# A change to a kernel

A Trainium2 kernel in Tile for eight cores. Each change is traced through the code before it is run; then its result is given, and at the end why.

## The inputs

From the reference program:

~~~python
kernel_name = 'mk_adj_ffn_d1_adj_r2_d910b6'
~~~

The reference program's inputs, by name, type and shape, before any split over the cores:

~~~text
x: bfloat16 [64, 128, 128]
adj: bfloat16 [64, 128, 128]
L0_gnn_Wv: bfloat16 [128, 128]
L0_gnn_bv: bfloat16 [128]
L0_gnn_Wk: bfloat16 [128, 128]
L0_gnn_bk: bfloat16 [128]
L0_gnn_Wq: bfloat16 [128, 128]
L0_gnn_bq: bfloat16 [128]
L0_gnn_Wo: bfloat16 [128, 128]
L0_gnn_bo: bfloat16 [128]
L0_ffn_Wr: bfloat16 [128, 8]
L0_ffn_br: bfloat16 [8]
L0_ffn_W1: bfloat16 [8, 128, 256]
L0_ffn_b1: bfloat16 [8, 256]
L0_ffn_W2: bfloat16 [8, 256, 128]
L0_ffn_b2: bfloat16 [8, 128]
L0_ffn_gamma: bfloat16 [128]
L0_ffn_beta: bfloat16 [128]
~~~

## The kernel

This version passes the check below. Lines that stand in the diff are not repeated here, as marked.

~~~python
import ml_dtypes
import numpy as np
import concourse.bass as bass
import concourse.tile as tile
from concourse import mybir
from concourse.libnrt import (
    PhysicalAddress,
    get_dma_mask_from_physical,
    logical_to_physical_core_id,
)
F32 = mybir.dt.float32
BF16 = mybir.dt.bfloat16
U32 = mybir.dt.uint32
AF = mybir.ActivationFunctionType
OP = mybir.AluOpType
AX = mybir.AxisListType
ENG = mybir.EngineType
NB = 8
N = 128
D = 128
E = 8
F = 256
NEG = 9000000000000000.0
EPS = 1e-5
# ... lines 25 to 62 stand in the diff
def kernel(tc, ins, outs):
    nc = tc.nc
    out = outs[0]
    with (
        tc.sbuf_pool(name="const", bufs=1) as cst,
# ... lines 68 to 79 stand in the diff
def _body(tc, nc, ins, out, cst, wk, ps, every, recv_rw, cc):
    def ps_tile(shape, dt, tag, bufs, name=None):
        return ps.tile(shape, dt, name=name or tag, tag=tag, bufs=bufs)
    def ld(eng, dst, src):
# ... lines 84 to 97 stand in the diff
    ldx(nc.scalar, 0, 1)
    ld(nc.sync, W["Wq"][:], ins["L0_gnn_Wq"][:, :])
    ld(nc.scalar, W["Wk"][:], ins["L0_gnn_Wk"][:, :])
# ... lines 101 to 123 stand in the diff
    ld(nc.sync, W2[:], ins["L0_ffn_W2"][:, :, :].rearrange("e (c f) d -> f e c d", c=2))
    ld(nc.sync, gam[:], ins["L0_ffn_gamma"][:].unsqueeze(0).broadcast_to([128, D]))
    warm = cst.tile([128, 512], BF16, name="warm")
    identf = cst.tile([128, 128], F32, name="identf")
    onesq = cst.tile([128, 128], F32, name="onesq")
    ident = cst.tile([128, 128], BF16, name="ident")
    negd = [cst.tile([128, 128], BF16, name=f"negd{i}") for i in range(3)]
    invn = cst.tile([128, 128], BF16, name="invn")
    epst = cst.tile([128, 1], F32, name="epst")
    iotap = cst.tile([128, 1], F32, name="iotap")
    mhalf = cst.tile([128, CHUNK], F32, name="mhalf")
    b1 = cst.tile([128, F], BF16, name="b1")
    b2 = cst.tile([128, D], BF16, name="b2")
    id8 = identf[0:8, 0:8].unsqueeze(1).broadcast_to([8, 2, 8])
    idpm = cst.tile([8, 2, 8], F32, name="idpm")
    idhalf = cst.tile([8, 2, 8], F32, name="idhalf")
    yi = cst.tile([32, 32], U32, name="yi")
    dg = cst.tile([128, 2, 8], F32, name="dg")
# ... lines 142 to 147 stand in the diff
        ld(nc.gpsimd, bcol[k][:], ins["L0_gnn_" + k][:].unsqueeze(1))
    nc.vector.memset(invn[:], 1.0 / N)
    nc.vector.memset(epst[:], EPS)
    nc.vector.tensor_copy(ident[:], identf[:])
    rem = float(np.float32(NEG))
    for i in range(3):
        p = float(np.float32(rem).astype(ml_dtypes.bfloat16))
        nc.vector.tensor_scalar(out=negd[i][:], in0=ident[:], scalar1=p, scalar2=None, op0=OP.mult)
        rem -= p
    assert rem == 0.0
    nc.gpsimd.iota(iotap[:], pattern=[[0, 1]], base=0, channel_multiplier=1,
                   allow_small_or_imprecise_dtypes=True)
    nc.gpsimd.memset(mhalf[:], -0.5)
    scr = ps_tile([128, 512], F32, "small", 1)
    def warm_pe(n, cols=384):
        for _ in range(n):
            nc.tensor.matmul(scr[:, 128:128 + cols], lhsT=warm[:, 0:128], rhs=warm[:, 0:cols], start=True, stop=True)
    warm_pe(12)
    def flat(ap):
        return ap.rearrange("p b d -> p (b d)")
    x2 = cst.tile([128, NB, D], BF16, name="x2")
    xn2 = cst.tile([128, NB, D], BF16, name="xn2")
    xn2T = cst.tile([128, NB, D], BF16, name="xn2T")
    xb = cst.tile([128, NB, D], BF16, name="xb")
    mk = cst.tile([128, NB, N], BF16, name="mk")
# ... lines 173 to 190 stand in the diff
                    v[f"st{tag}{j}"] = st
                return emit
            def aggr(j):
                return lambda: nc.vector.bn_aggr(out=v["mv" + tag][:, j, :], in_=v[f"st{tag}{j}"][:])
            def ln():
                nc.scalar.activation(out=new("lv" + tag, [128, 2], F32)[:], in_=v["mv" + tag][:, :, 1], func=AF.Ln,
                                     bias=epst[:])
            def ex():
                nc.scalar.activation(out=new("rs" + tag, [128, 2], F32)[:], in_=v["lv" + tag][:], func=AF.Exp,
                                     scale=-0.5)
            def neg():
                nc.gpsimd.tensor_scalar(out=new("nm" + tag, [128, 2], F32)[:], in0=v["mv" + tag][:, :, 0],
                                        scalar1=-1.0, scalar2=0.0, op0=OP.mult, op1=OP.add)
            def apply(j):
                def emit():
                    d = dst()
                    if on_pool:
                        nc.gpsimd.tensor_scalar(out=d[:, j, :], in0=src()[:, j, :], scalar1=v["nm" + tag][:, j:j + 1],
                                                scalar2=v["rs" + tag][:, j:j + 1], op0=OP.add, op1=OP.mult)
                    else:
                        nc.vector.tensor_scalar(out=d[:, j, :], in0=src()[:, j, :], scalar1=v["mv" + tag][:, j, 0:1],
                                                scalar2=v["rs" + tag][:, j:j + 1], op0=OP.subtract, op1=OP.mult)
                return emit
            for j in range(2):
                op(f"st{tag}{j}", "D", 202, after, stats(j), at=after_ns)
            for j in range(2):
                op(f"ag{tag}{j}", "D", 75, [f"st{tag}{j}"], aggr(j))
            op("ln" + tag, "A", 188, [f"ag{tag}0", f"ag{tag}1"], ln)
            op("ex" + tag, "A", 95, ["ln" + tag], ex)
            deps = ["ex" + tag]
            if on_pool:
                op("ng" + tag, "G", 152, [f"ag{tag}0", f"ag{tag}1"], neg)
                deps.append("ng" + tag)
            for j in range(2):
                op(f"ap{tag}{j}", "G" if on_pool else "D", 421 if on_pool else 223, deps, apply(j))
        def flip(name, src, dst, after, eng):
            def t(j):
                def emit():
                    if j == 0:
                        v[name] = ps_tile([128, 2, 128], BF16, "tp", 2)
                    nc.tensor.transpose(v[name][:, j, :], src()[:, j, :], ident[:])
                return emit
            def evac():
                if eng == "A":
                    nc.scalar.copy(dst(), v[name][:])
                else:
                    nc.vector.tensor_copy(dst(), v[name][:])
            for j in range(2):
                deps = [a.replace("#", str(j)) for a in after] + ([f"{name}0"] if j else [])
                op(f"{name}{j}", "P", 60, deps, t(j), **({"alloc": "tp"} if j == 0 else {}))
            op(name, eng, 264 if eng == "A" else 198, [f"{name}0", f"{name}1"], evac, free="tp")
        norm("1", lambda: xs[c], lambda: v.get("xn") or new("xn", [128, 2, D]), [], c > 0, X_NS[c])
        flip("xT", lambda: v["xn"], lambda: new("xnT", [128, 2, D])[:], ["ap1#"], "D")
        def proj(k):
            def emit():
                v["p" + k] = ps_tile([128, 2, 128], F32, "qkv", 2)
                nc.tensor.matmul(flat(v["p" + k][:]), lhsT=W["W" + k][:], rhs=flat(v["xnT"][:]), start=True, stop=True)
            return emit
        def relu(k):
            def emit():
                t = new(k + "T", [128, 2, 128])
                if k == "k":
                    nc.vector.tensor_scalar(out=flat(t[:]), in0=flat(v["pk"][:]), scalar1=bcol["bk"][:], scalar2=0.0,
                                            op0=OP.add, op1=OP.max)
                else:
                    nc.scalar.activation(out=flat(t[:]), in_=flat(v["p" + k][:]), func=AF.Relu, bias=bcol["b" + k][:])
            return emit
        for k in ("q", "k", "v"):
            op("p" + k, "P", 120, ["xT"], proj(k), alloc="qkv")
            op(k, "D" if k == "k" else "A", 392 if k == "k" else 358, ["p" + k], relu(k), free="qkv")
        if c % 2 == 0:
            def mask():
                g = c // 2
                nc.gpsimd.tensor_scalar(
                    out=mk[:, 4 * g:4 * g + 4, :].rearrange("p b (h q) -> p b h q", h=2),
                    in0=adj[g][:].rearrange("p b (q h) -> p b h q", h=2),
                    scalar1=-1.0, scalar2=1.0, op0=OP.add, op1=OP.mult)
            op("mk", "G", 577, [], mask, at=ADJ_NS[c // 2])
        def masked():
            v["s"] = ps_tile([128, 2, N], F32, "s", 2)
            for i in range(3):
                nc.tensor.matmul(flat(v["s"][:]), lhsT=negd[i][:], rhs=flat(pair(mk, c)), start=(i == 0), stop=False)
        def scores():
            for j in range(2):
                nc.tensor.matmul(v["s"][:, j, :], lhsT=v["qT"][:, j, :], rhs=v["kT"][:, j, :], start=False,
                                 stop=(j == 1))
        def rowmax():
            nc.vector.tensor_reduce(out=new("nmx", [128, 2], F32)[:], in_=v["s"][:], axis=AX.X, op=OP.max, negate=True)
        def expo(j):
            def emit():
                if j == 0:
                    new("pr", [128, 2, N])
                    new("rsum", [128, 2], F32)
                nc.scalar.activation(out=v["pr"][:, j, :], in_=v["s"][:, j, :], func=AF.Exp, bias=v["nmx"][:, j:j + 1],
                                     accum_out=v["rsum"][:, j:j + 1])
            return emit
        op("masked", "P", 330, [f"mk.{c - c % 2}"], masked, alloc="s")
        op("s", "P", 120, ["masked", "q", "k"], scores)
        op("mx", "D", 331, ["s"], rowmax)
# ... lines 290 to 304 stand in the diff
            v["o"] = ps_tile([128, 2, D], F32, "vo", 1)
            for j in range(2):
                nc.tensor.matmul(v["o"][:, j, :], lhsT=v["pT_sb"][:, j, :], rhs=v["vw"][:, j, :], start=True, stop=True)
        def relu_o(j):
            def emit():
                if j == 0:
                    new("ro", [128, 2, D])
                nc.scalar.activation(out=v["ro"][:, j, :], in_=v["o"][:, j, :], func=AF.Relu, scale=v["rinv"][:, j:j + 1])
            return emit
        op("o", "P", 120, ["pT", "vw"], mix, alloc="vo")
# ... lines 315 to 321 stand in the diff
                nc.tensor.matmul(xbar_ps[:, i:i + 1], lhsT=xn2[:, i, :], rhs=invn[:, 0:1], start=True, stop=True)
        op("xm", "P", 100, ["ap20", "ap21"], means)
        flip("x2T", lambda: pair(xn2, c), lambda: pair(xn2T, c), ["ap2#"], "A")
        op("xb", "G", 623, ["x2"],
           lambda: nc.gpsimd.tensor_tensor(out=pair(xb, c), in0=pair(x2, c),
                                           in1=bet[:].unsqueeze(1).broadcast_to([128, 2, D]), op=OP.add))
    for c in range(NCH):
# ... lines 329 to 365 stand in the diff
        why = "max_index over 8 expert scores gives 0..7"
        regs = {}
        def load_regs(q, s):
            _, vals = nc.values_load_multi_w_load_instructions(
                yiT[s:s + 1, 4 * q:4 * q + 4], engines=[ENG.PE], min_val=0, max_val=E - 1,
                skip_runtime_bounds_check_because=why)
            for i, v in enumerate(vals):
                regs[s, 4 * q + i] = v
        nc.vector.tensor_tensor(out=dg[0:8], in0=id8, in1=yi[0:8, 0:2].unsqueeze(2).broadcast_to([8, 2, 8]),
                                op=OP.mult)
# ... lines 376 to 542 stand in the diff
    late("l.b1", 500, lambda: ld(nc.gpsimd, b1[0:8, :], ins["L0_ffn_b1"][:, :]), at=12500)
    late("l.b2", 500, lambda: ld(nc.gpsimd, b2[0:8, :], ins["L0_ffn_b2"][:, :]), at=12500)
    for t, name in ((yi, "yi"), (dg, "dg"), (wd, "wd")):
        late("z." + name, 80, lambda t=t: nc.gpsimd.memset(t[:], 0))
    for s in range(2):
        late(f"k.pm{s}", 157, lambda s=s: nc.gpsimd.tensor_scalar(
            out=idpm[:, s], in0=identf[0:8, 0:8], scalar1=s - 0.5, scalar2=0.0, op0=OP.mult, op1=OP.add))
# ... lines 550 to 556 stand in the diff
    return sum(
        get_dma_mask_from_physical(logical_to_physical_core_id(me + r, node4), dst).bit_count()
        for r in range(1, 8)
    )
~~~

## The check

Each version is built for the chip and then run in the instruction-level simulator with its race detector on. The run must end, and the outputs must be finite and agree with the reference within bounds. A version can fail by a data race, a semaphore race, a deadlock, NaN or inf, wrong values, a read of memory that it has not written, or a refusal by the build. The simulator fills memory that was never written with NaN and refuses most reads of bytes that still belong to an earlier tile. Tile gives a tile its slot at its first write; tiles of one tag take their slots in the order in which the code first writes them, while other ready work may be reordered; a deadlock over slots is found when the kernel is built.

## Change 1, to the kernel above

~~~diff
--- before.py
+++ after.py
@@ -25,38 +25,62 @@
 CHUNK = 2
 NCH = NB // CHUNK
 GROUPS = [list(range(8))]
-X_NS = (3000, 4300, 6300, 7700)
-ADJ_NS = (5300, 8800)
+X_NS = (3020, 4780, 6300, 6300)
+ADJ_NS = (4900, 8400)
 WO_NS = 7000
 class _Plan:
     LAT = {"P": 200, "A": 145, "D": 135, "G": 110}
-    def __init__(self):
-        self.ops = {}
-    def add(self, name, eng, ns, deps, emit, rank, alloc=None, free=None, at=0):
-        self.ops[name] = (eng, ns, deps, emit, rank, alloc, free, at)
-    def run(self, rings):
-        end, busy = {}, {}
-        slots = {t: [0] * n for t, n in rings.items()}
+    def __init__(self, rings, fill=None):
+        self.ops, self.rings, self.fill = {}, rings, fill
+    def add(self, name, eng, ns, deps, emit, alloc=None, free=None, at=0, order=0):
+        self.ops[name] = (eng, ns, deps, emit, alloc, free, at, order)
+    def _tails(self):
+        users = {}
+        for n, o in self.ops.items():
+            for d in o[2]:
+                users.setdefault(d, []).append(n)
+        tails = {}
+        def tail(n):
+            if n not in tails:
+                eng, ns = self.ops[n][:2]
+                tails[n] = ns + max([self.LAT[eng] + tail(u) for u in users.get(n, [])] + [0])
+            return tails[n]
+        for n in self.ops:
+            tail(n)
+        return tails
+    def simulate(self, beta):
+        tails = self._tails()
+        end, busy, order = {}, {}, []
+        slots = {t: [0] * n for t, n in self.rings.items()}
         left = dict(self.ops)
         while left:
             best = None
-            for k, (name, (eng, ns, deps, emit, rank, alloc, free, at)) in enumerate(left.items()):
+            for k, (name, (eng, ns, deps, _, alloc, free, at, pos)) in enumerate(left.items()):
                 if any(d not in end for d in deps) or (alloc and not slots[alloc]):
                     continue
                 t = max([at, busy.get(eng, 0)] + [end[d] + self.LAT[self.ops[d][0]] for d in deps])
                 if alloc:
                     t = max(t, min(slots[alloc]))
-                if best is None or (t, rank, k) < best[0]:
-                    best = ((t, rank, k), name)
-            (t, _, _), name = best
-            eng, ns, deps, emit, rank, alloc, free, at = left.pop(name)
-            emit()
+                key = (t - beta * tails[name] + pos, k)
+                if best is None or key < best[0]:
+                    best = (key, t, name)
+            _, t, name = best
+            eng, ns, _, _, alloc, free, _, _ = left.pop(name)
+            order.append((name, t - busy.get(eng, 0)))
             end[name] = busy[eng] = t + ns
             if alloc:
                 slots[alloc].remove(min(slots[alloc]))
             if free:
                 slots[free].append(t + ns + self.LAT[eng])
-        return max(end.values())
+        return max(end.values()), order
+    def run(self):
+        span, order = min(self.simulate(b / 20) for b in range(0, 21))
+        for name, gap in order:
+            eng, _, _, emit = self.ops[name][:4]
+            if eng == "P" and self.fill:
+                self.fill(gap)
+            emit()
+        return span
 def input_shard_spec():
     ax = ("core_a", "core_b", "hbm")
     return {"x": (ax, None, None), "adj": (ax, None, None)}
@@ -68,12 +92,12 @@
         tc.sbuf_pool(name="work", bufs=2) as wk,
         tc.psum_pool(name="ps", bufs=1) as ps,
     ):
-        every = cst.tile([128, NCH, 8, CHUNK * D], BF16, name="every")
-        recv_rw = cst.tile([64, E], F32, name="recv_rw")
+        every = [cst.tile([128, 8, CHUNK * D], BF16, name=f"every{c}") for c in range(NCH)]
+        recv_rw = cst.tile([64, E + 1], F32, name="recv_rw")
         with tc.collective(
             replica_groups=GROUPS,
-            shared_outs=[every[:], recv_rw[:]],
-            sems=1 + 2 * NCH,
+            shared_outs=[e[:] for e in every] + [recv_rw[:]],
+            sems=1 + NCH,
         ) as cc:
             with tc.manual_schedule(engines={ENG.PE, ENG.Activation, ENG.DVE, ENG.Pool, ENG.SP}):
                 _body(tc, nc, ins, out, cst, wk, ps, every, recv_rw, cc)
@@ -84,14 +108,15 @@
         eng.dma_start(out=dst, in_=src)
     gam = cst.tile([128, D], BF16, name="gam")
     bet = cst.tile([128, D], BF16, name="bet")
-    xs = [cst.tile([128, 2, D], BF16, name=f"xs{c}") for c in range(NCH)]
+    xq = [cst.tile([128, n, D], BF16, name=f"xs{i}") for i, n in enumerate((2, 2, 4))]
+    xs = [xq[0][:], xq[1][:], xq[2][:, 0:2], xq[2][:, 2:4]]
     adj = [cst.tile([128, 4, N], BF16, name=f"adj{g}") for g in range(2)]
     W = {k: cst.tile([128, 128], BF16, name=k) for k in ("Wq", "Wk", "Wv", "Wo")}
     bcol = {k: cst.tile([128, 1], BF16, name=k) for k in ("bq", "bk", "bv")}
     def tokens(ap, b, n, h):
         return ap[b:b + n].rearrange("b (q h) d -> h q b d", h=2)[h]
-    def ldx(eng, c, h):
-        ld(eng, xs[c][h * 64:(h + 1) * 64], tokens(ins["x"], 2 * c, 2, h))
+    def ldx(eng, i, h):
+        ld(eng, xq[i][h * 64:(h + 1) * 64], tokens(ins["x"], 2 * i, (2, 2, 4)[i], h))
     def ldadj(eng, g, h):
         ld(eng, adj[g][h * 64:(h + 1) * 64], tokens(ins["adj"], 4 * g, 4, h))
     ldx(nc.sync, 0, 0)
@@ -101,23 +126,19 @@
     nc.scalar.preload_act_table_set("natural_log_exp_and_others")
     ldx(nc.sync, 1, 0)
     ldx(nc.sync, 1, 1)
-    ldadj(nc.sync, 0, 0)
-    ldadj(nc.sync, 0, 1)
     ld(nc.sync, W["Wv"][:], ins["L0_gnn_Wv"][:, :])
-    for h in range(2):
-        ldx(nc.sync, 2, h)
+    ldx(nc.sync, 2, 0)
+    ldx(nc.sync, 2, 1)
     ld(nc.sync, W["Wo"][:], ins["L0_gnn_Wo"][:, :])
     bo128 = cst.tile([128, D], BF16, name="bo128")
     ld(nc.sync, bo128[:], ins["L0_gnn_bo"][:].unsqueeze(0).broadcast_to([128, D]))
-    for h in range(2):
-        ldx(nc.sync, 3, h)
     ldadj(nc.sync, 1, 0)
     ldadj(nc.sync, 1, 1)
     ld(nc.sync, bet[:], ins["L0_ffn_beta"][:].unsqueeze(0).broadcast_to([128, D]))
     Wr16 = cst.tile([128, E], BF16, name="Wr16")
     ld(nc.sync, Wr16[:], ins["L0_ffn_Wr"][:, :])
-    br16 = cst.tile([8, E], BF16, name="br16")
-    ld(nc.sync, br16[:], ins["L0_ffn_br"][:].unsqueeze(0).broadcast_to([8, E]))
+    br16 = cst.tile([128, E], BF16, name="br16")
+    ld(nc.sync, br16[:], ins["L0_ffn_br"][:].unsqueeze(0).broadcast_to([128, E]))
     W1 = cst.tile([128, E, F], BF16, name="W1")
     ld(nc.sync, W1[:], ins["L0_ffn_W1"][:, :, :].rearrange("e d f -> d e f"))
     W2 = cst.tile([128, E, 2, D], BF16, name="W2")
@@ -142,6 +163,8 @@
     wd = cst.tile([128, 2, 8], F32, name="wd")
     nc.vector.memset(warm[:], 0.0)
     nc.vector.memset(onesq[:], 1.0)
+    ldadj(nc.gpsimd, 0, 0)
+    ldadj(nc.gpsimd, 0, 1)
     nc.gpsimd.affine_select(out=identf[:], in_=onesq[:], pattern=[[-1, 128]], base=0,
                             channel_multiplier=1, compare_op=OP.is_equal, fill=0.0)
     for k in ("bq", "bk", "bv"):
@@ -173,18 +196,21 @@
     xbar_ps = scr[:, 0:NB]
     def pair(t, c):
         return t[:, 2 * c:2 * c + 2]
-    plan = _Plan()
+    def fill_pe(gap):
+        if 170 < gap < 4000:
+            warm_pe(int((gap - 60) / 110), 128)
+    plan = _Plan({"tp": 2, "qkv": 2, "s": 2, "vo": 1}, fill_pe)
     def add_pair(c):
         v = {}
         def new(name, shape, dt=BF16):
             v[name] = wk.tile(shape, dt, name=name, bufs=4)
             return v[name]
         def op(name, eng, ns, deps, emit, **kw):
-            plan.add(f"{name}.{c}", eng, ns, [d if "." in d else f"{d}.{c}" for d in deps], emit, rank=c, **kw)
+            plan.add(f"{name}.{c}", eng, ns, [d if "." in d else f"{d}.{c}" for d in deps], emit, order=400 * c, **kw)
         def norm(tag, src, dst, after, on_pool, after_ns=0):
             def stats(j):
                 def emit():
-                    if j == 0:
+                    if "mv" + tag not in v:
                         new("mv" + tag, [128, 2, 2], F32)
                     st = wk.tile([128, 6], F32, name="st" + tag, bufs=4)
                     nc.vector.bn_stats(out=st[:], in_=src()[:, j, :])
@@ -290,15 +316,15 @@
         op("e0", "A", 344, ["mx"], expo(0))
         op("e1", "A", 344, ["mx", "e0"], expo(1), free="s")
         def values():
-            v["vw_ps"] = ps_tile([128, 2, D], F32, "vo", 1)
+            v["vw_ps"] = ps_tile([128, 2, D], F32, "qkv", 2)
             nc.tensor.matmul(flat(v["vw_ps"][:]), lhsT=invn[:], rhs=bo128[:].unsqueeze(1).broadcast_to([128, 2, D]),
                              start=True, stop=False)
             for j in range(2):
                 nc.tensor.matmul(v["vw_ps"][:, j, :], lhsT=v["vT"][:, j, :], rhs=W["Wo"][:], start=False,
                                  stop=(j == 1))
-        op("vp", "P", 230, ["v"], values, alloc="vo", at=WO_NS)
+        op("vp", "P", 230, ["v"], values, alloc="qkv", at=WO_NS)
         op("vw", "A", 264, ["vp"], lambda: nc.scalar.copy(flat(new("vw", [128, 2, D])[:]), flat(v["vw_ps"][:])),
-           free="vo")
+           free="qkv")
         flip("pT", lambda: v["pr"], lambda: new("pT_sb", [128, 2, N])[:], ["e#"], "D")
         op("ri", "D", 81, ["e1"], lambda: nc.vector.reciprocal(new("rinv", [128, 2], F32)[:], v["rsum"][:]))
         def mix():
@@ -315,7 +341,7 @@
         op("ro0", "A", 251, ["o", "ri"], relu_o(0))
         op("ro1", "A", 251, ["o", "ri", "ro0"], relu_o(1), free="vo")
         op("x2", "D", 202, ["ro0", "ro1"],
-           lambda: nc.vector.tensor_tensor(out=pair(x2, c), in0=v["ro"][:], in1=xs[c][:], op=OP.add))
+           lambda: nc.vector.tensor_tensor(out=pair(x2, c), in0=v["ro"][:], in1=xs[c], op=OP.add))
         norm("2", lambda: pair(x2, c), lambda: pair(xn2, c), ["x2"], False)
         def means():
             for i in (2 * c, 2 * c + 1):
@@ -329,37 +355,37 @@
         add_pair(c)
     def _route_and_ffn():
         xbar = cst.tile([128, NB], F32, name="xbar")
-        nc.vector.tensor_copy(xbar[:], xbar_ps[:])
         lg_ps = ps_tile([8, E], F32, "vo", 1)
-        nc.tensor.matmul(lg_ps[:], lhsT=xbar[:], rhs=Wr[:], start=True, stop=True)
-        lg = wk.tile([8, E], F32, name="lg")
-        nc.vector.tensor_tensor(out=lg[:], in0=lg_ps[:], in1=br16[:], op=OP.add)
+        nc.tensor.matmul(lg_ps[:], lhsT=inv8[:], rhs=br[:], start=True, stop=False)
+        nc.vector.tensor_copy(xbar[:], xbar_ps)
+        nc.tensor.matmul(lg_ps[:], lhsT=xbar[:], rhs=Wr[:], start=False, stop=True)
         nm = wk.tile([8, 1], F32, name="nm")
-        nc.vector.tensor_reduce(out=nm[:], in_=lg[:], axis=AX.X, op=OP.max, negate=True)
-        ex = wk.tile([8, E], F32, name="ex")
-        sx = wk.tile([8, 1], F32, name="sx")
-        nc.scalar.activation(out=ex[:], in_=lg[:], func=AF.Exp, bias=nm[:], accum_out=sx[:])
+        nc.vector.tensor_reduce(out=nm[:], in_=lg_ps[:], axis=AX.X, op=OP.max, negate=True)
+        ex = cst.tile([8, E + 1], F32, name="ex")
+        nc.scalar.activation(out=ex[:, 0:E], in_=lg_ps[:], func=AF.Exp, bias=nm[:], accum_out=ex[:, E:E + 1])
         nc.scalar.preload_act_table_set("gelu_and_others")
+        inc = cc.remote_dma_broadcast_einops(recv_rw[:], ex[:], remote_sem=cc.sems[0],
+                                             repeat="R p f -> S (R p) f")
+        warm_pe(9, 256)
+        cap = 1280.0 / 128.0
         rx = wk.tile([8, 1], F32, name="rx")
-        nc.vector.reciprocal(rx[:], sx[:])
-        rw = cst.tile([8, E], F32, name="rw")
-        nc.vector.tensor_scalar(out=rw[:], in0=ex[:], scalar1=rx[:], scalar2=None, op0=OP.mult)
-        inc = cc.remote_dma_broadcast_einops(recv_rw[:], rw[:], remote_sem=cc.sems[0],
-                                             repeat="R p f -> S (R p) f")
-        warm_pe(6)
-        cap = 1280.0 / 128.0
+        nc.vector.reciprocal(rx[:], ex[:, E:E + 1])
         rwc = cst.tile([8, E], F32, name="rwc")
-        nc.vector.tensor_scalar(out=rwc[:], in0=rw[:], scalar1=cap, scalar2=None, op0=OP.mult)
+        nc.vector.tensor_scalar(out=rwc[:], in0=ex[:, 0:E], scalar1=rx[:], scalar2=cap, op0=OP.mult, op1=OP.mult)
         cc.wait_inc(cc.sems[0], inc, acquire=[recv_rw[:]])
+        rr = wk.tile([64, 1], F32, name="rr")
+        nc.vector.reciprocal(rr[:], recv_rw[:, E:E + 1])
         ld_ps = ps_tile([8, E], F32, "vo", 1)
-        nc.tensor.matmul(ld_ps[:], lhsT=onesq[0:64, 0:8], rhs=recv_rw[:], start=True, stop=True)
-        warm_pe(3)
+        nc.tensor.matmul(ld_ps[:], lhsT=rr[:].broadcast_to([64, 8]), rhs=recv_rw[:, 0:E], start=True, stop=True)
+        warm_pe(5, 256)
         rl = wk.tile([8, E], F32, name="rl")
         nc.vector.reciprocal(rl[:], ld_ps[:])
         y = wk.tile([8, E], F32, name="y")
         nc.vector.scalar_tensor_tensor(out=y[:], in0=rl[:], scalar=1.0 / cap, in1=rwc[:], op0=OP.min, op1=OP.mult)
         ym = wk.tile([8, 8], F32, name="ym")
         nc.vector.max(out=ym[:], in_=y[:])
+        nym = wk.tile([8, 1], F32, name="nym")
+        nc.gpsimd.tensor_scalar(out=nym[:], in0=ym[:, 0:1], scalar1=-0.5, scalar2=0.0, op0=OP.mult, op1=OP.add)
         nc.vector.max_index(out=yi[0:8, 0:8], in_max=ym[:], in_values=y[:])
         yiT = cst.tile([32, 32], U32, name="yiT")
         nc.vector.transpose(yiT[:], yi[:])
@@ -376,167 +402,197 @@
         ix_ps = ps_tile([128, 2, 8], F32, "vo", 1)
         load_regs(0, 0)
         nc.tensor.matmul(ix_ps[:], lhsT=onesq[:], rhs=dg[:], start=True, stop=True)
-        load_regs(0, 1)
-        nym = wk.tile([8, 1], F32, name="nym")
-        nc.vector.tensor_scalar(out=nym[:], in0=ym[:, 0:1], scalar1=-0.5, scalar2=None, op0=OP.mult)
         th = wk.tile([8, E], F32, name="th")
         nc.scalar.activation(out=th[:], in_=ym[:], func=AF.Tanh, bias=nym[:], scale=0.5)
         dn = wk.tile([8, E], F32, name="dn")
         nc.vector.tensor_scalar(out=dn[:], in0=th[:], scalar1=-1.0, scalar2=1.0, op0=OP.mult, op1=OP.add)
         nc.vector.reciprocal(dn[:], dn[:])
         es = wk.tile([8, E], F32, name="es")
-        nc.vector.scalar_tensor_tensor(out=es[:], in0=th[:], scalar=1.0, in1=dn[:], op0=OP.add, op1=OP.mult)
+        ssum = wk.tile([8, 1], F32, name="ssum")
+        nc.vector.scalar_tensor_tensor(out=es[:], in0=th[:], scalar=1.0, in1=dn[:], op0=OP.add, op1=OP.mult,
+                                       accum_out=ssum[:])
         ohb = cst.tile([128, 2, 8], BF16, name="ohb")
         nc.vector.tensor_scalar(out=ohb[:], in0=ix_ps[:], scalar1=iotap[:], scalar2=None, op0=OP.is_equal)
-        ssum = wk.tile([8, 1], F32, name="ssum")
-        nc.vector.tensor_reduce(out=ssum[:], in_=es[:], axis=AX.X, op=OP.add)
+        sinv = wk.tile([8, 1], F32, name="sinv")
+        nc.vector.reciprocal(sinv[:], ssum[:])
         dp = wk.tile([8, 1], F32, name="dp")
         nc.vector.tensor_scalar(out=dp[:], in0=es[:, 1:2], scalar1=es[:, 0:1], scalar2=0.5, op0=OP.subtract,
                                 op1=OP.mult)
-        sinv = wk.tile([8, 1], F32, name="sinv")
-        nc.vector.reciprocal(sinv[:], ssum[:])
         tt = wk.tile([8, 1], F32, name="tt")
         nc.scalar.activation(out=tt[:], in_=dp[:], func=AF.Tanh, scale=sinv[:])
         nc.vector.scalar_tensor_tensor(out=wd[0:8], in0=idpm[:], scalar=tt[:], in1=idhalf[:], op0=OP.mult, op1=OP.add)
+        wb = cst.tile([128, 2, 8], F32, name="wb")
+        ow = cst.tile([128, 2, 8], F32, name="ow")
+        ohw = cst.tile([128, 8], BF16, name="ohw")
         ob = [cst.tile([128, CHUNK, D], BF16, name=f"ob{c}") for c in range(NCH)]
         ov = out[:, :, :].rearrange("(r c j) (q h) d -> c (j q) r (h d)", r=8, c=NCH, h=2)
         oo = out[:, :, :].rearrange("(r c j) (q h) d -> r c h q j d", r=8, c=NCH, h=2)
-        hts, hgs, hws, zs, mvs, rs, zns = {}, {}, {}, {}, {}, {}, {}
-        def f_hidden(c):
+        ffn = _Plan({"qkv": 2, "s": 2, "vo": 1, "tp": 2})
+        add = ffn.add
+        wb_ps = {}
+        def spread_w():
+            wb_ps[0] = ps_tile([128, 2, 8], F32, "vo", 1)
+            nc.tensor.matmul(wb_ps[0][:], lhsT=onesq[:], rhs=wd[:], start=True, stop=True)
+        add("wp", "P", 60, [], spread_w, at=1500, alloc="vo")
+        add("wb", "D", 81, ["wp"], lambda: nc.vector.tensor_copy(wb[:], wb_ps[0][:]), free="vo")
+        add("ow", "D", 85, ["wb"], lambda: nc.vector.tensor_tensor(out=ow[:], in0=ohb[:], in1=wb[:], op=OP.mult))
+        add("ohw", "D", 77, ["ow"],
+            lambda: nc.vector.tensor_tensor(out=ohw[:], in0=ow[:, 0, :], in1=ow[:, 1, :], op=OP.add))
+        add("lr01", "P", 250, ["h0s0"], lambda: load_regs(0, 1))
+        add("lr10", "P", 250, ["h1s1"], lambda: load_regs(1, 0))
+        add("lr11", "P", 250, ["lr10"], lambda: load_regs(1, 1))
+        def add_chunk(c):
             b0 = CHUNK * c
-            hts[c] = []
+            last = c == NCH - 1
+            v = {}
+            def hidden(s):
+                def emit():
+                    for k in range(2):
+                        if s == 0:
+                            v["h", k] = ps_tile([128, 2, CHUNK, N], F32, ("qkv", "s")[k], 2)
+                        for j in range(CHUNK):
+                            nc.tensor.matmul(
+                                v["h", k][:, s, j, :],
+                                lhsT=W1[:, bass.ds(regs[s, b0 + j], 1), k * 128:(k + 1) * 128].rearrange(
+                                    "p o f -> p (o f)"),
+                                rhs=xn2T[:, b0 + j, :], start=(s == 0 and j == 0), stop=False)
+                return emit
+            def bias(k):
+                return lambda: nc.tensor.matmul(
+                    v["h", k][:].rearrange("p s j n -> p (s j n)"), lhsT=b1[:, k * 128:(k + 1) * 128],
+                    rhs=ohb[:, :, b0:b0 + CHUNK].unsqueeze(3).broadcast_to([128, 2, CHUNK, N]), start=False, stop=True)
+            def gelu(k):
+                def emit():
+                    if "hg" not in v:
+                        v["hg"] = wk.tile([128, 2, 2, CHUNK, N], BF16, name="hg", bufs=4)
+                    nc.scalar.activation(out=v["hg"][:, k].rearrange("p s j n -> p (s j n)"),
+                                         in_=v["h", k][:].rearrange("p s j n -> p (s j n)"), func=AF.Gelu)
+                return emit
+            def weigh(j, s, eng):
+                def emit():
+                    if "hw" not in v:
+                        v["hw"] = wk.tile([128, 2, 2, CHUNK, N], BF16, name="hw", bufs=4)
+                    eng.tensor_scalar(out=v["hw"][:, :, s, j], in0=v["hg"][:, :, s, j],
+                                      scalar1=wb[:, s, b0 + j:b0 + j + 1], scalar2=0.0, op0=OP.mult, op1=OP.add)
+                return emit
+            add(f"h{c}s0", "P", 330, ["lr11"] if c > 1 else [], hidden(0))
+            add(f"h{c}s1", "P", 330, [f"h{c}s0", "lr01"], hidden(1))
             for k in range(2):
-                h_ps = ps_tile([128, 2, CHUNK, N], F32, "qkv" if k == 0 else "s", 2)
-                for s in range(2):
+                add(f"b{c}{k}", "P", 250, [f"h{c}s1"], bias(k), at=700)
+                add(f"g{c}{k}", "A", 478, [f"b{c}{k}"], gelu(k))
+            if c >= 2:
+                o = ffn.ops[f"h{c}s0"]
+                ffn.ops[f"h{c}s0"] = o[:2] + (o[2] + [f"g{c - 2}1"],) + o[3:]
+            def residual():
+                if last:
+                    t = [ps_tile([128, CHUNK, D], F32, "tp", 2), ps_tile([128, CHUNK, D], F32, "qkv", 2)]
+                    v["z"] = [t[0][:, 0, :], t[1][:, 0, :]]
+                else:
+                    t = ps_tile([128, CHUNK, D], F32, "tp" if c % 2 else "vo", 2 if c % 2 else 1)
+                    v["z"] = [t[:, 0, :], t[:, 1, :]]
+                if last:
                     for j in range(CHUNK):
-                        nc.tensor.matmul(
-                            h_ps[:, s, j, :],
-                            lhsT=W1[:, bass.ds(regs[s, b0 + j], 1), k * 128:(k + 1) * 128].rearrange("p o f -> p (o f)"),
-                            rhs=xn2T[:, b0 + j, :], start=(s == 0 and j == 0), stop=False)
-                hts[c].append(h_ps)
-            for k in range(2):
-                nc.tensor.matmul(hts[c][k][:].rearrange("p s j n -> p (s j n)"), lhsT=b1[:, k * 128:(k + 1) * 128],
-                                 rhs=ohb[:, :, b0:b0 + CHUNK].unsqueeze(3).broadcast_to([128, 2, CHUNK, N]),
-                                 start=False, stop=True)
-        def f_gelu(c):
-            hgs[c] = wk.tile([128, 2, 2, CHUNK, N], BF16, name="hg", bufs=3)
-            for k in range(2):
-                nc.scalar.activation(out=hgs[c][:, k].rearrange("p s j n -> p (s j n)"),
-                                     in_=hts[c][k][:].rearrange("p s j n -> p (s j n)"), func=AF.Gelu)
-        def f_weigh(c):
-            b0 = CHUNK * c
-            hws[c] = wk.tile([128, 2, 2, CHUNK, N], BF16, name="hw", bufs=3)
+                        nc.tensor.matmul(v["z"][j], lhsT=ident[:], rhs=xn2[:, b0 + j, :], start=True, stop=False)
+                else:
+                    nc.tensor.matmul(flat(t[:]), lhsT=ident[:], rhs=flat(pair(xn2, c)), start=True, stop=False)
+                for j in range(CHUNK):
+                    nc.tensor.matmul(v["z"][j], lhsT=ohw[:, b0 + j:b0 + j + 1].broadcast_to([128, N]), rhs=b2[:],
+                                     start=False, stop=False)
+            def experts(j, s):
+                def emit():
+                    for k in range(2):
+                        nc.tensor.matmul(v["z"][j], lhsT=v["hw"][:, k, s, j, :],
+                                         rhs=W2[:, bass.ds(regs[s, b0 + j], 1), k, :].rearrange("p o d -> p (o d)"),
+                                         start=False, stop=(s == 1 and k == 1 and (last or j == CHUNK - 1)))
+                return emit
+            add(f"z{c}", "P", 230, ["ohw"] + ([f"zx{c - 2}"] if c == 2 else []), residual)
             for j in range(CHUNK):
                 for s in range(2):
-                    eng = nc.gpsimd if (s == 1 and j == CHUNK - 1) else nc.vector
-                    eng.tensor_scalar(out=hws[c][:, :, s, j], in0=hgs[c][:, :, s, j],
-                                      scalar1=wb[:, s, b0 + j:b0 + j + 1], scalar2=0.0, op0=OP.mult, op1=OP.add)
-        def f_mix(c):
-            b0 = CHUNK * c
-            z_ps = zs[c] = ps_tile([128, CHUNK, D], F32, "tp" if c % 2 else "vo", 2 if c % 2 else 1)
-            nc.tensor.matmul(flat(z_ps[:]), lhsT=ident[:], rhs=flat(pair(xn2, c)), start=True, stop=False)
+                    pool = s == 1 and j == CHUNK - 1 and not last
+                    add(f"w{c}{j}{s}", "G" if pool else "D", 445 if pool else 196, [f"g{c}1", "wb"],
+                        weigh(j, s, nc.gpsimd if pool else nc.vector))
+                    add(f"m{c}{j}{s}", "P", 150, [f"w{c}{j}{s}", f"z{c}"] + ([f"m{c}{j}0"] if s else []), experts(j, s))
+            def stats(j):
+                def emit():
+                    if "mv" not in v:
+                        v["mv"] = wk.tile([128, CHUNK, 2], F32, name="mv3", bufs=4)
+                    v["st", j] = wk.tile([128, 6], F32, name="st3", bufs=8)
+                    nc.vector.bn_stats(out=v["st", j][:], in_=v["z"][j])
+                return emit
+            def tiny(name, shape=(128, CHUNK)):
+                v[name] = wk.tile(list(shape), F32, name=name, bufs=4)
+                return v[name][:]
             for j in range(CHUNK):
-                nc.tensor.matmul(z_ps[:, j, :], lhsT=ohw[:, b0 + j:b0 + j + 1].broadcast_to([128, N]), rhs=b2[:],
-                                 start=False, stop=False)
-            for j in range(CHUNK):
-                for s in range(2):
-                    for k in range(2):
-                        nc.tensor.matmul(z_ps[:, j, :], lhsT=hws[c][:, k, s, j, :],
-                                         rhs=W2[:, bass.ds(regs[s, b0 + j], 1), k, :].rearrange("p o d -> p (o d)"),
-                                         start=False, stop=(j == CHUNK - 1 and s == 1 and k == 1))
-        def f_stats(c):
-            mv = mvs[c] = wk.tile([128, CHUNK, 2], F32, name="mv3", bufs=4)
-            for j in range(CHUNK):
-                st = wk.tile([128, 6], F32, name="st3", bufs=4)
-                nc.vector.bn_stats(out=st[:], in_=zs[c][:, j, :])
-                nc.vector.bn_aggr(out=mv[:, j, :], in_=st[:])
-            ve = wk.tile([128, CHUNK], F32, name="ve", bufs=4)
-            nc.vector.tensor_scalar(out=ve[:], in0=mv[:, :, 1], scalar1=EPS, scalar2=None, op0=OP.add)
-            mn = wk.tile([128, CHUNK], F32, name="mn", bufs=4)
-            nc.vector.tensor_scalar(out=mn[:], in0=mv[:, :, 0], scalar1=-1.0, scalar2=None, op0=OP.mult)
-            r3 = wk.tile([128, CHUNK], F32, name="r3", bufs=4)
-            nc.gpsimd.tensor_tensor(out=r3[:], in0=ve[:], in1=mhalf[:], op=OP.pow)
-            nmr = wk.tile([128, CHUNK], F32, name="nmr", bufs=4)
-            nc.gpsimd.tensor_tensor(out=nmr[:], in0=mn[:], in1=r3[:], op=OP.mult)
-            rs[c] = (r3, nmr)
-        def f_scale(c):
-            r3, nmr = rs[c]
-            zns[c] = wk.tile([128, CHUNK, D], BF16, name="zn", bufs=3)
-            for j in range(CHUNK):
-                nc.scalar.activation(out=zns[c][:, j, :], in_=zs[c][:, j, :], func=AF.Identity, scale=r3[:, j:j + 1],
-                                     bias=nmr[:, j:j + 1])
-        def f_done(c):
-            zg = wk.tile([128, CHUNK, D], BF16, name="zg")
-            nc.vector.tensor_tensor(out=zg[:], in0=zns[c][:], in1=gam[:].unsqueeze(1).broadcast_to([128, CHUNK, D]),
-                                    op=OP.mult)
-            nc.vector.tensor_tensor(out=ob[c][:], in0=zg[:], in1=pair(xb, c), op=OP.add)
-        def f_send(c):
-            arrived, left = cc.sems[1 + c], cc.sems[1 + NCH + c]
+                add(f"st{c}{j}", "D", 198, [f"m{c}{j}1"] + ([] if last else [f"m{c}{1 - j}1"]), stats(j))
+                add(f"ag{c}{j}", "D", 75, [f"st{c}{j}"],
+                    lambda j=j: nc.vector.bn_aggr(out=v["mv"][:, j, :], in_=v["st", j][:]))
+            ag = [f"ag{c}{j}" for j in range(CHUNK)]
+            add(f"ve{c}", "D", 70, ag, lambda: nc.vector.tensor_scalar(
+                out=tiny("ve"), in0=v["mv"][:, :, 1], scalar1=EPS, scalar2=None, op0=OP.add))
+            add(f"r{c}", "G", 664, [f"ve{c}"], lambda: nc.gpsimd.tensor_tensor(
+                out=tiny("r3"), in0=v["ve"][:], in1=mhalf[:], op=OP.pow))
+            if last:
+                def centre(j):
+                    def emit():
+                        if "zc" not in v:
+                            v["zc"] = wk.tile([128, CHUNK, D], F32, name="zc")
+                        nc.vector.scalar_tensor_tensor(out=v["zc"][:, j], in0=v["z"][j], scalar=v["mv"][:, j, 0:1],
+                                                       in1=gam[:], op0=OP.subtract, op1=OP.mult)
+                    return emit
+                for j in range(CHUNK):
+                    add(f"zc{c}{j}", "D", 263, [f"ve{c}"], centre(j))
+                    add(f"o{c}{j}", "D", 263, [f"r{c}", f"zc{c}{j}"], lambda j=j: nc.vector.scalar_tensor_tensor(
+                        out=ob[c][:, j, :], in0=v["zc"][:, j], scalar=v["r3"][:, j:j + 1], in1=xb[:, b0 + j, :],
+                        op0=OP.mult, op1=OP.add))
+                done = [f"o{c}{j}" for j in range(CHUNK)]
+            else:
+                add(f"mn{c}", "D", 70, ag, lambda: nc.vector.tensor_scalar(
+                    out=tiny("mn"), in0=v["mv"][:, :, 0], scalar1=-1.0, scalar2=None, op0=OP.mult))
+                add(f"nm{c}", "G", 146, [f"r{c}", f"mn{c}"], lambda: nc.gpsimd.tensor_tensor(
+                    out=tiny("nmr"), in0=v["mn"][:], in1=v["r3"][:], op=OP.mult))
+                def scale(j):
+                    def emit():
+                        if "zn" not in v:
+                            v["zn"] = wk.tile([128, CHUNK, D], BF16, name="zn", bufs=4)
+                        nc.scalar.activation(out=v["zn"][:, j, :], in_=v["z"][j], func=AF.Identity,
+                                             scale=v["r3"][:, j:j + 1], bias=v["nmr"][:, j:j + 1])
+                    return emit
+                def gain():
+                    v["zg"] = wk.tile([128, CHUNK, D], BF16, name="zg", bufs=4)
+                    nc.vector.tensor_tensor(out=v["zg"][:], in0=v["zn"][:],
+                                            in1=gam[:].unsqueeze(1).broadcast_to([128, CHUNK, D]), op=OP.mult)
+                add(f"zn{c}0", "A", 344, [f"nm{c}"], scale(0))
+                add(f"zx{c}", "A", 344, [f"nm{c}", f"zn{c}0"], scale(1))
+                add(f"zg{c}", "D", 202, [f"zn{c}0", f"zx{c}"], gain)
+                add(f"o{c}", "D", 202, [f"zg{c}"], lambda: nc.vector.tensor_tensor(
+                    out=ob[c][:], in0=v["zg"][:], in1=pair(xb, c), op=OP.add))
+                done = [f"o{c}"]
+            add(f"send{c}", "G", 200, done + ([f"send{c - 1}"] if c else []), lambda: send(c))
+        def send(c):
+            for h in range(2):
+                nc.scalar.dma_start(out=oo[0, c, h], in_=ob[c][h * 64:(h + 1) * 64])
             for arm in tc.SwitchCoreId([ENG.Pool, ENG.SP], n=256):
                 node4 = int(arm) // 128
                 me = arm.logical
                 r = me % 8
                 if r == 0:
-                    for h in range(2):
-                        nc.sync.dma_start(out=oo[0, c, h], in_=ob[c][h * 64:(h + 1) * 64])
-                    cc.wait_inc(arrived, _arrivals(me, node4), acquire=[every[:, c]])
-                    nc.sync.dma_start(out=ov[c, :, 1:], in_=every[:, c, 1:])
+                    cc.wait_inc(cc.sems[1 + c], _arrivals(me, node4), acquire=[every[c][:]])
+                    nc.sync.dma_start(out=ov[c, :, 1:], in_=every[c][:, 1:])
                     continue
                 src = logical_to_physical_core_id(me, node4)
                 dst = logical_to_physical_core_id(me - r, node4)
-                mask = get_dma_mask_from_physical(src, dst)
                 pa = PhysicalAddress.from_phys(dst)
                 quads = [(h, j) for h in range(2) for j in range(CHUNK)]
                 cc.remote_dma_fused([bass.RemoteDMATransfer(
-                    dma_engine_mask=mask,
+                    dma_engine_mask=get_dma_mask_from_physical(src, dst),
                     pieces=[([ob[c][h * 64:(h + 1) * 64, j, :]],
-                             [bass.Dst(every[j * 64:(j + 1) * 64, c, r, h * D:(h + 1) * D], rid=arm.pa.rid, pnc=pa.pnc,
-                                       write_sem=arrived.sem)]) for h, j in quads])], local_sem=left)
-                cc.wait_inc(left, mask.bit_count(), acquire_for_writing=[ob[c][:]])
-        f_hidden(0)
-        f_gelu(0)
-        wb_ps = ps_tile([128, 2, 8], F32, "vo", 1)
-        nc.tensor.matmul(wb_ps[:], lhsT=onesq[:], rhs=wd[:], start=True, stop=True)
-        wb = cst.tile([128, 2, 8], F32, name="wb")
-        nc.vector.tensor_copy(wb[:], wb_ps[:])
-        ow = cst.tile([128, 2, 8], F32, name="ow")
-        nc.vector.tensor_tensor(out=ow[:], in0=ohb[:], in1=wb[:], op=OP.mult)
-        ohw = cst.tile([128, 8], BF16, name="ohw")
-        nc.vector.tensor_tensor(out=ohw[:], in0=ow[:, 0, :], in1=ow[:, 1, :], op=OP.add)
-        f_hidden(1)
-        f_gelu(1)
-        f_weigh(0)
-        load_regs(1, 0)
-        load_regs(1, 1)
-        f_mix(0)
-        f_hidden(2)
-        f_gelu(2)
-        f_weigh(1)
-        f_stats(0)
-        f_mix(1)
-        f_hidden(3)
-        f_weigh(2)
-        f_scale(0)
-        f_stats(1)
-        f_done(0)
-        f_mix(2)
-        f_gelu(3)
-        f_weigh(3)
-        f_scale(1)
-        f_stats(2)
-        f_done(1)
-        f_send(0)
-        f_mix(3)
-        f_scale(2)
-        f_stats(3)
-        f_done(2)
-        f_send(1)
-        f_scale(3)
-        f_done(3)
-        f_send(2)
-        f_send(3)
+                             [bass.Dst(every[c][j * 64:(j + 1) * 64, r, h * D:(h + 1) * D], rid=arm.pa.rid,
+                                       pnc=pa.pnc, write_sem=cc.sems[1 + c].sem)]) for h, j in quads])])
+        for c in range(NCH):
+            add_chunk(c)
+        ffn.run()
     def late(name, ns, emit, at=12000):
-        plan.add(name, "G", ns, [], emit, rank=9, at=at)
+        plan.add(name, "G", ns, [], emit, at=at)
     Wr = cst.tile([128, E], F32, name="Wr")
     late("z.b1", 241, lambda: nc.gpsimd.memset(b1[:], 0.0))
     late("z.b2", 135, lambda: nc.gpsimd.memset(b2[:], 0.0))
@@ -550,7 +606,11 @@
     late("k.half", 163, lambda: nc.gpsimd.tensor_scalar(out=idhalf[:], in0=id8, scalar1=0.5, scalar2=0.0,
                                                         op0=OP.mult, op1=OP.add))
     late("k.wr", 130, lambda: nc.gpsimd.tensor_copy(Wr[:], Wr16[:]), at=14000)
-    plan.run({"tp": 2, "qkv": 2, "s": 2, "vo": 1})
+    br = cst.tile([128, E], F32, name="br")
+    late("k.br", 130, lambda: nc.gpsimd.tensor_copy(br[:], br16[:]), at=14000)
+    inv8 = cst.tile([128, 8], F32, name="inv8")
+    late("k.i8", 60, lambda: nc.gpsimd.memset(inv8[:], 1.0 / 128.0), at=14000)
+    plan.run()
     _route_and_ffn()
 def _arrivals(me, node4):
     dst = logical_to_physical_core_id(me, node4)
~~~

### Trace

1. Hunks in order.
 - Planner: `_Plan` gains `rings`, `fill`, `_tails` and `simulate(beta)`. `run` takes the shortest of 21 simulated orders and emits in that order.
 - Buffers: `every` is split into four tiles, `recv_rw` becomes [64, 9], and sems go from 9 to 5.
 - Loads: x becomes three tiles `xq`, adj group 0 moves to the Pool queue, and `br16` is widened to 128 partitions.
 - GNN part: `order=400*c`, and `vw_ps` moves from tag "vo" to "qkv".
 - Routing: the bias enters by matmul (`inv8`, `br`), unnormalised `ex` is broadcast, and `rr` normalises on receipt.
 - FFN: the hand-ordered calls give way to `ffn = _Plan(...)` with `add_chunk(c)`, using PSUM tags qkv, s, vo and tp. The send drops `left` and its wait.
 - Late ops: `br`, `inv8`.

2. x loads. `xq[2]` is [128, 4, D], filled by `ldx(nc.sync, 2, 0)` and `(2, 1)` with batches 4..7. `xs[2]` and `xs[3]` are its slices, so batches 4-5 and 6-7 agree. Both partition halves are written.

3. Router bias. `inv8` is 1/128 over 128 partitions and `br` holds the same row on each. Then `lhsT=inv8, rhs=br` gives 128·(1/128)·br = br on [8, 8]. The second matmul has `start=False` on the same tile, so it adds. `br` and `inv8` are written by late ops before `plan.run()` returns, hence before the read.

4. Router exchange. `ex` carries the sum in column 8, and `recv_rw` is [8·8, 9]. `rr` is 1/sum on 64 rows, and `rr.broadcast_to([64, 8])` as lhsT gives the sum over rows of ex/sum, which is the old load. The wait `cc.wait_inc(cc.sems[0], inc, acquire=[recv_rw[:]])` precedes `rr`. The value is unchanged.

5. Semaphores. sems[0] serves the router and sems[1..4] the four chunks: 1 + NCH = 5. Does dropping `left` leave `ob[c]` exposed? Each `ob[c]` is its own tile, written once, so nothing overwrites it after the send. Core r=0 still waits `_arrivals` before reading `every[c]`. It closes.

6. FFN banks. [128, 2, 2, 128] fp32 is 512 values, one 2 KiB bank. A chunk takes one "qkv" bank (k=0) and one "s" bank (k=1), two slots each. Chunks 0 and 1 take the two slots of each tag, and chunk 2 needs chunk 0's or chunk 1's tiles released, each after its last reader: `g00` or `g10` for "qkv", `g01` or `g11` for "s". The plan's `add(f"h{c}s0", ...)` passes no `alloc`, so the planner knows this only through `o[2] + [f"g{c - 2}1"]`. That names `g01`, not `g00`.

7. Does anything else put `g00` before `g01`? The lines are `add(f"b{c}{k}", "P", 250, [f"h{c}s1"], ...)` and `add(f"g{c}{k}", "A", 478, [f"b{c}{k}"], gelu(k))`. No edge joins k=0 to k=1. The weighing depends on `[f"g{c}1", "wb"]`, yet reads `v["hg"][:, :, s, j]`, both k halves. No op names `g00` as a dependency. By contrast `e1` names `e0` and `zx` names `zn0`.

8. Tails. With no users, tail(g00) = 478 and tail(b00) = 250 + 200 + 478 = 928. b01 leads through g01 to h20, the weighings, the stats and the chained sends, several thousand ns. The key is `t - beta * tails[name] + pos` with pos 0 here. For beta = 0 the tie falls to insertion index, so b00 and g00 go first. For any positive beta b01 beats b00 at equal t.

9. First trips by hand. h0s0 runs 0–330, h1s0 can follow, lr01 takes about 660–910, and h0s1 about 1110–1440. b01 is ready near 1640 and ends near 1890; g01 runs about 2090–2568. With beta 0.5 and a tail near 5000, g01's key is about 2090−2500 = −410, against b00's 1890−464 = 1426. g01 is picked, so h2s0 becomes available at about 2713, with key near 2713−2500 = 213, still below b00's. h2s0 is then emitted on PE before b00. The crossover is about 2713−1890 = 823 over a tail difference of about 4000, so beta near 0.2.

10. Consequence of that order. `tc.manual_schedule` lists PE and Activation, so emission order is engine order. h2s0 makes the third "qkv" tile and waits for the release of chunk 0's or chunk 1's. Chunk 0's release needs b00 (PE) and then g00. b00 stands behind h2s0 on the same queue, and g00 waits for b00. Chunk 1's b10 has the same short tail and is deferred likewise. PE waits for a slot that only later PE work frees.

11. Which beta does `min` pick? PE work is about 2640 (h) + 750 (register loads) + 2000 (b) + 920 (z) + 2400 (m) + 60 = 8770 ns, and the last chunk's stats, pow, output and send follow the last m. Deferring the four b*0 ops (1000 ns) and four g*0 ops (1912 ns) off the critical path lets them overlap that tail, which shortens the simulated span. beta = 0 keeps them in line. The minimum thus favours a positive beta; the exact winner was not computed here.

12. Small positive beta, about 0.05. After g01 at T, w000 has key T+145−0.05·8857 ≈ T−298 and g00 has T−24. The weighing is emitted before the gelu that fills `hg[:, 0]`, a read of unwritten bytes. That variant also fails, later, in the run.

13. Other slots. wp precedes z0 on "vo" by way of `ohw`; z2 names `zx0`; z3 takes one "tp" and one "qkv" slot, and the remaining qkv slot can still rotate for h2 and h3. These alone do not lock.

14. Forecast. The missing k=0 ordering is the fault. With larger beta it becomes a slot cycle found when the kernel is built, ahead of any run; with small beta it is an unwritten read; only beta = 0 escapes. A deadlock is the likeliest first failure.

Verdict before the run: it deadlocks (chance of passing: 17 in 100).

### Result

The version deadlocked.

~~~text
concourse.bass_interp.DeadlockException: Deadlock detected!
Tile qkv_774 (needed by I-775, InstMatmult from kernel.py::454) is waiting for a slot of tag 'qkv' (without tag= or offset=, a tile's tag is its name) of pool 'ps' (bufs=2); all of that tag's slots are held by qkv_702, qkv_721.
If the tiles on a line above must be live at the same time, raise bufs= for their tag or give some of them another tag.
Core 0, ins I-776, InstMatmult from kernel.py::454 deadlocked waiting for instruction I-775, InstMatmult from kernel.py::454 to start in instruction I-776
Core 0, ins I-778, InstMatmult from kernel.py::454 deadlocked waiting for instruction I-776, InstMatmult from kernel.py::454 to start in instruction I-778
Core 0, ins I-785, InstMatmult from kernel.py::461 deadlocked waiting for instruction I-779, InstMatmult from kernel.py::454 to start in instruction I-785
Core 0, ins I-787, InstMatmult from kernel.py::454 deadlocked waiting for instruction I-785, InstMatmult from kernel.py::461 to start in instruction I-787
Core 0, ins I-788, InstMatmult from kernel.py::454 deadlocked waiting for instruction I-775, InstMatmult from kernels/tile_own_a
~~~

## Trying a fix

Steps 7 and 10 found it: I-775 is chunk 2's hidden matmul, qkv_702 and qkv_721 are chunks 0 and 1, and bias I-785 queues behind it. `g{c}1` must follow `g{c}0`, covering slot reuse and weighing. `z3`'s unplanned "qkv" tile needs ordering too.

~~~diff
--- before.py
+++ after.py
@@ -480,5 +480,5 @@
             for k in range(2):
                 add(f"b{c}{k}", "P", 250, [f"h{c}s1"], bias(k), at=700)
-                add(f"g{c}{k}", "A", 478, [f"b{c}{k}"], gelu(k))
+                add(f"g{c}{k}", "A", 478, [f"b{c}{k}"] + ([f"g{c}0"] if k else []), gelu(k))
             if c >= 2:
                 o = ffn.ops[f"h{c}s0"]
@@ -506,5 +506,6 @@
                                          start=False, stop=(s == 1 and k == 1 and (last or j == CHUNK - 1)))
                 return emit
-            add(f"z{c}", "P", 230, ["ohw"] + ([f"zx{c - 2}"] if c == 2 else []), residual)
+            add(f"z{c}", "P", 230, ["ohw"] + ([f"zx{c - 2}"] if c == 2 else [])
+                + ([f"h{c}s0", f"g{c - 1}1"] if last else []), residual)
             for j in range(CHUNK):
                 for s in range(2):
~~~

Chunks 2 and 3 now start after both gelus of chunks 0 and 1, so their "qkv" and "s" slots are free in every simulated order, and each weighing follows both halves of `hg`. `z3` follows `h3s0` and `g21`, so only chunk 3 holds a "qkv" slot then. No edge closes a cycle. The remaining risk is a fault in the changed send or router that the build refusal hid. Chance of passing: 79 in 100.

The patched version gave wrong values.

~~~text
AssertionError: relative error 7.896534e-02 > 2e-2
assert 0.07896534453966482 < 0.02
~~~

### A second try, on top of the first

The deadlock is gone, and another fault that it hid now shows. The message gives only a relative error of 7.896534e-02, so the source is inferred from the code. `z.b1` and `z.b2` zero all of `b1` and `b2`; `l.b1` and `l.b2` then load rows 0:8. All pass an empty dependency list. The old `(t, rank, k)` key kept `at` 12000 ahead of 12500, ties going to insertion. The new `t - beta * tails[name] + pos` favours long ops: with Pool free at 12404, `l.b2` has 12500 - 500 beta against 12404 - 135 beta for `z.b2`, so it leads above beta 0.26. Once Pool is busy past 12500, any positive beta puts either load first. The memset then wipes the expert bias, with no unwritten read. A repair that keeps the memsets must order each load after its memset; explicit dependencies hold for every beta.

~~~diff
--- before.py
+++ after.py
@@ -593,11 +593,11 @@
             add_chunk(c)
         ffn.run()
-    def late(name, ns, emit, at=12000):
-        plan.add(name, "G", ns, [], emit, at=at)
+    def late(name, ns, emit, at=12000, deps=()):
+        plan.add(name, "G", ns, list(deps), emit, at=at)
     Wr = cst.tile([128, E], F32, name="Wr")
     late("z.b1", 241, lambda: nc.gpsimd.memset(b1[:], 0.0))
     late("z.b2", 135, lambda: nc.gpsimd.memset(b2[:], 0.0))
-    late("l.b1", 500, lambda: ld(nc.gpsimd, b1[0:8, :], ins["L0_ffn_b1"][:, :]), at=12500)
-    late("l.b2", 500, lambda: ld(nc.gpsimd, b2[0:8, :], ins["L0_ffn_b2"][:, :]), at=12500)
+    late("l.b1", 500, lambda: ld(nc.gpsimd, b1[0:8, :], ins["L0_ffn_b1"][:, :]), at=12500, deps=["z.b1"])
+    late("l.b2", 500, lambda: ld(nc.gpsimd, b2[0:8, :], ins["L0_ffn_b2"][:, :]), at=12500, deps=["z.b2"])
     for t, name in ((yi, "yi"), (dg, "dg"), (wd, "wd")):
         late("z." + name, 80, lambda t=t: nc.gpsimd.memset(t[:], 0))
~~~

Both loads are now emitted after their memsets for every beta, so Tile orders the writes and rows 0:8 keep the expert biases. The names match those passed to `plan.add`, and no cycle or buffer is added. The other late ops write separate tiles. Missing biases suit a moderate error, but the message names no tensor, so a second value fault in the router or sends remains possible. Chance of passing: 80 in 100.

The patched version passed the check.

The run confirms that ordering `l.b1` and `l.b2` after their memsets, the only change in this try, clears the value error; the patched version was not run on a chip. Together the two patches cure both faults. They give up freedom of order: `z3` now waits for `g21`, more than a free "qkv" slot needs. The FFN's h and z slots stay undeclared in `ffn`. No run tested the `z3` edge alone.

- The first try says "`g{c}1` must follow `g{c}0`"; naming both gelus in `h{c}s0` and in the weighings would serve too.
- Its chunk numbers are inferred, since the message prints none.
- Its "The remaining risk is a fault in the changed send or router" was too narrow: the fault that showed next lay in the planner's order of the late ops.
- The last forecast's "The other late ops write separate tiles" is false for `k.pm0` and `k.pm1`, which write disjoint slices of `idpm`.
- Pool being free at 12404 is an assumed time, and there `l.b1` ties with `l.b2` and goes first.

## Why change 1 failed

Tile makes a third tile of a tag with `bufs=2` wait until a holder's last use, read or write, is done, and under `tc.manual_schedule` emission order is engine order on the engines it lists. Before the change, the hand-written calls placed `f_gelu(0)` ahead of `f_hidden(2)` and `f_gelu(1)` ahead of `f_hidden(3)`. They also made `f_mix(3)` take a "tp" tile, not a "qkv" one.

The second fault follows another rule: Tile orders two writes to the same bytes as they are emitted, so a reversed pair is consistent and draws no race report, and only the comparison with the reference shows it. Before the change the planner's start-time key protected the bias loads without any declared dependency.

On a chip. The build stops while the instructions are being ordered, so no program exists and nothing reaches a chip.

The trace in hindsight. Steps 6, 7 and 10 decided the deadlock, and the run bears out its kind. It prints no winning beta, so steps 9 and 11 remain estimates. Step 9 also has false numbers: `h2s0` names `lr11` as well as `g01`, and with `h0s1` ending at 1440 as the step has it, `h1s1`, `lr10` and `lr11` hold it until 2870 at the earliest, not 2713; the tail of `g01`, which runs through `zx0` and `z2`, is over 9000, not near 5000. Neither changes its conclusion that `h2s0` is picked before `b00` at beta 0.5.

Step 12's read before `g00` was not run; in the patched version `g{c}1` names `g{c}0`, so the weighings follow both halves. Step 13's "These alone do not lock" has no ground in the code: `z3` took its "qkv" slot unannounced, and nothing printed ordered it after `g10` or `g20`. Step 14's "only beta = 0 escapes" is unproven for the same reason.

No step examined the order of the late ops that share a tile. Step 14's "The missing k=0 ordering is the fault" therefore left out the bias loads, whose fault the deadlock hid until the first try.

To carry over. When a planner's emission order binds the engines, check that every op that opens a tile, in PSUM or SBUF, is ordered after the last use of the slot it needs, by a declared slot or by dependencies. Check too that every two ops that touch the same bytes, at least one of them writing, are joined by a path of dependencies where their order matters: a key based on start times may keep the order by luck, and a change of the key can lose it.
